# A change to a kernel

A Trainium2 kernel in raw Bass. Each change is traced through the code before it is run; then its result is given, and at the end why.

## The inputs

From the reference program:

~~~python
kernel_name = 'mk_seq_preln_d1_jaxref_r4_0dbe1c'
_drawn_inputs = setup_inputs
def setup_inputs(seed: int=0):
    np.random.seed(seed)
    _w = jnp.asarray
    def _L0_attn_setup():
        import jax, jax.numpy as jnp
        import numpy as np
        import math
        D_MODEL = 256
        NUM_HEADS = 16
        HEAD = D_MODEL // NUM_HEADS
        EPS = 1e-05
        def _layernorm(x, w, b):
            mean = jnp.mean(x, axis=-1, keepdims=True)
            var = jnp.var(x, axis=-1, keepdims=True)
            return (x - mean) * w / jnp.sqrt(var + EPS) + b
        key = jax.random.key(seed)
        ks = jax.random.split(key, 5)
        x = jax.random.normal(ks[0], (2, 512, D_MODEL), dtype=jnp.float32)
        wq = jax.random.uniform(ks[1], (NUM_HEADS, D_MODEL, HEAD), dtype=jnp.float32) * 0.02
        wk = jax.random.uniform(ks[2], (NUM_HEADS, D_MODEL, HEAD), dtype=jnp.float32) * 0.02
        wv = jax.random.uniform(ks[3], (NUM_HEADS, D_MODEL, HEAD), dtype=jnp.float32) * 0.02
        wo = jax.random.uniform(ks[4], (D_MODEL, D_MODEL), dtype=jnp.float32) * 0.02
        ln_w = jnp.ones((D_MODEL,), dtype=jnp.float32)
        ln_b = jnp.zeros((D_MODEL,), dtype=jnp.float32)
        return {'x': x, 'ln_w': ln_w, 'ln_b': ln_b, 'wq': wq, 'wk': wk, 'wv': wv, 'wo': wo}
    _L0_attn_in = _L0_attn_setup()
    def _L0_ffn_setup():
        import jax, jax.numpy as jnp
        import numpy as np
        B, T, E, C, H, G = (2, 512, 8, 256, 512, 16)
        key = jax.random.key(seed)
        ks = jax.random.split(key, 7)
        return {'hidden_states': jax.random.normal(ks[0], (B, T, C), jnp.float32), 'w_red': jax.random.normal(ks[1], (C, G), jnp.float32) * 0.02, 'wg': jax.random.normal(ks[2], (E, G), jnp.float32), 'W1': jax.random.normal(ks[3], (E, C, H), jnp.float32) * 0.02, 'b1': jax.random.normal(ks[4], (E, H), jnp.float32) * 0.02, 'W2': jax.random.normal(ks[5], (E, H, C), jnp.float32) * 0.02, 'b2': jax.random.normal(ks[6], (E, C), jnp.float32) * 0.02}
    _L0_ffn_in = _L0_ffn_setup()
    _d = {'L0_attn_x': _L0_attn_in['x'], 'L0_attn_ln_w': _L0_attn_in['ln_w'], 'L0_attn_ln_b': _L0_attn_in['ln_b'], 'L0_attn_wq': _L0_attn_in['wq'], 'L0_attn_wk': _L0_attn_in['wk'], 'L0_attn_wv': _L0_attn_in['wv'], 'L0_attn_wo': _L0_attn_in['wo'], 'L0_ffn_w_red': _L0_ffn_in['w_red'], 'L0_ffn_wg': _L0_ffn_in['wg'], 'L0_ffn_W1': _L0_ffn_in['W1'], 'L0_ffn_b1': _L0_ffn_in['b1'], 'L0_ffn_W2': _L0_ffn_in['W2'], 'L0_ffn_b2': _L0_ffn_in['b2']}
    _x0 = _d['L0_attn_x']
    _d['L0_attn_x'] = jax.random.normal(jax.random.fold_in(jax.random.key(seed), 1), (8, 1024, 256), dtype=_x0.dtype)
    del _x0
    return _d
def setup_inputs(seed=0):
    import zlib
    import numpy as np
    out = dict(_drawn_inputs(seed))
    spreads = {'L0_attn_ln_w': (1.0, 0.6), 'L0_attn_ln_b': (0.0, 0.404)}
    factors = {'L0_attn_wq': 8.0,
     'L0_attn_wk': 8.0,
     'L0_attn_wv': 8.0,
     'L0_attn_wo': 8.0,
     'L0_ffn_w_red': 7.83,
     'L0_ffn_wg': 7.818,
     'L0_ffn_W1': 7.767,
     'L0_ffn_b1': 64.0,
     'L0_ffn_W2': 7.547,
     'L0_ffn_b2': 200.0}
    for name, (base, spread) in spreads.items():
        noise = np.random.default_rng([zlib.crc32(name.encode()), seed]).standard_normal(out[name].shape)
        drawn = base * np.exp(spread * noise) if base else spread * noise
        out[name] = jnp.asarray(drawn.astype(out[name].dtype))
    for name, factor in factors.items():
        out[name] = (out[name] * factor).astype(out[name].dtype)
    return out
~~~

## The kernel

This version passes the check below. Parts that the changes do not touch are left out, as marked.

~~~python
from contextlib import ExitStack
import concourse.bass as bass
from concourse import mybir
P = 128
F32 = mybir.dt.float32
BF16 = mybir.dt.bfloat16
I32 = mybir.dt.int32
U32 = mybir.dt.uint32
ALU = mybir.AluOpType
ACT = mybir.ActivationFunctionType
X = mybir.AxisListType.X
B, S, D = 8, 1024, 256
H, HD = 16, 16
NTOK = B * S
DK = D // P
E, FF, RED = 8, 512, 16
FK = FF // P
EPS = 1e-5
CH = 512
CT = CH // P
NCH = NTOK // CH
PARTS = 3
GH = 4
GROUPS = B * H // GH
PAIRS = GROUPS // 2
ST = S // P
VW = 32
# ... lines 28 to 32 left out
REGION = NTOK + P
ROWW = D + 4
TILES = NTOK // P + E - 1
# ... lines 36 to 39 left out
def wait(eng, sem, value):
    if isinstance(value, int) and value <= 0:
        return
    eng.wait_ge(sem, value)
def wait_alone(eng, sem, value, passed):
    wait(eng, sem, value)
    if not isinstance(value, int):
        eng.sem_inc(passed, 1)
def load_stack(eng, stacks, group, blocks=range(6)):
    qparts, kparts, qst, kst, stack_in = stacks
    pair, h0 = group // 2, (group % 2) * GH * HD
    slot = group % STACKS
    heads = slice(h0, h0 + GH * HD)
    row = 0
    for part, times in Q_ROWS:
        for k in range(times):
# ... lines 56 to 58 left out
            eng.dma_start(qst[row:row + HD, slot].rearrange("e a h n -> e a (h n)"),
                          qparts[part, pair, group % 2].rearrange("a (e h) n -> e a (h n)", e=HD)
                          ).then_inc(stack_in[slot], 16)
            eng.dma_start(kst[row:row + HD, slot].rearrange("e h n -> e (h n)"),
                          kparts[k, pair, heads].rearrange("(e h) n -> e (h n)", e=HD)).then_inc(stack_in[slot], 16)
            row += HD
# ... lines 65 to 109 stand in the diff
            return ctx.enter_context(nc.sbuf_tensor(name, shape, dt))
        def sem(name):
            return ctx.enter_context(nc.semaphore(name))
        psum = ctx.enter_context(nc.psum_tensor("psum", [P, 8, 512], F32))
        c = dict(
            ident=sb("ident", [P, P]), identb=sb("identb", [P, P], BF16),
            mask=sb("mask", [P, P], BF16), below=sb("below", [P, P], BF16), ones=sb("ones", [P, P], BF16),
            lnw=sb("lnw", [P, DK]), lnb=sb("lnb", [P, DK]), minus_half=sb("minus_half", [P, CT]),
            counts=sb("counts", [P, E]), wr=sb("wr", [P, DK, E]), wo=sb("wo_sb", [P, DK, D]),
        )
        qst = sb("qst", [P, STACKS, 2, GH, CH], BF16)
        kst = sb("kst", [P, STACKS, GH, S], BF16)
# ... lines 122 to 130 stand in the diff
            mparts=sb("mparts", [P, 2, 4, GH * CT], BF16), mrest=sb("mrest", [P, 2, GH * CT]),
            mT=sb("mT", [PARTS * GH * CT, 2, P], BF16), causal=sb("causal", [P, S], BF16),
            masked_row=sb("masked_row", [P, 2, S], BF16), v_in=[sem(f"v_in{g}") for g in range(2)],
            causal_set=sem("causal_set"), v_columns_set=sem("v_columns_set"), pad_set=sem("pad_set"))
# ... lines 135 to 142 stand in the diff
        w2 = sb("w2_sb", [P, E * FK * D])
        b1s = sb("b1s", [P, E * FK])
        b2s = sb("b2s", [P, E * D])
        tile_row = sb("tile_row", [1, TILES], I32)
# ... lines 147 to 164 stand in the diff
            first[0](sp)
            second[0](sp)
            third[0](sp)
# ... lines 168 to 192 left out
def projections(nc, sem, psum, c, link, early, wo_in, x, ln_w, ln_b, wq, wk, wv, wo, w_red, wg,
                stacks, vrows, xz_dram):
    qparts, kparts, qst, kst, stack_in = stacks
    with ExitStack() as ctx:
        def sb(name, shape, dt=F32):
            return ctx.enter_context(nc.sbuf_tensor(name, shape, dt))
        ident, identb, mask, below, ones = c["ident"], c["identb"], c["mask"], c["below"], c["ones"]
# ... lines 200 to 226 left out
        router_in, router_dve, router_other = sem("router_in"), link["router_dve"], sem("router_other")
# ... lines 228 to 232 left out
        xz_out = link["xz_out"]
        turned, yT_ready = sem("turned"), sem("yT_ready")
        qk_ready, v_ready = sem("qk_ready"), sem("v_ready")
        part1, rest_ready, part2, part3 = sem("part1"), link["rest_ready"], sem("part2"), sem("part3")
# ... lines 237 to 239 left out
        def sync(sp):
# ... lines 241 to 244 left out
            def residual(i, u, load=True):
                wait(sp, xz_ready, lin(i, u, 2, 1, 1))
                sp.dma_start(xz_dram[lin(i, u, 2, 1)].rearrange("p (t d) -> p t d", d=D), xz[:, u]
                             ).then_inc(xz_out[u], 16)
                if load:
                    load_x(i + 1, u)
            def store(i, u, m):
                wait(sp, part3, lin(i, u, 2, 4, m + 1))
                pair = bass.ds(i + (m % 2) * B, 1)
                if m < 2:
                    for group in range(2):
                        dst = qparts[:, pair, group, u].rearrange("a o p n -> p (o a) n")
                        sp.dma_start(dst, parts[group * GH * HD:(group + 1) * GH * HD, u, m]).then_inc(parts_out[u], 16)
                else:
                    dst = kparts[:, pair, :, u * CH:(u + 1) * CH]
                    sp.dma_start(dst.rearrange("a o p n -> p (o a) n"), parts[:, u, m]).then_inc(parts_out[u], 16)
# ... lines 261 to 347 left out
        def vector(dve):
# ... lines 349 to 387 left out
            def normalised(i, u):
                wait(dve, rstd1_ready, lin(i, u, 2, 1, 1))
                wait(dve, yn_ready, lin(i, u, 2, 1, -1))
                for t in range(CT):
                    last = dve.tensor_scalar(z[:, u, t], xt[:, u, t], mv[:, u, t, 0:1], rstd1[:, u, t:t + 1],
                                             ALU.subtract, ALU.mult)
                last.then_inc(z_ready, 1)
            def residual(i, u):
# ... lines 396 to 431 left out
        def scalar(act):
# ... lines 433 to 453 left out
            def split(i, u, after=None, beyond=None):
# ... lines 455 to 457 left out
                def second(m):
                    wait(act, rest_ready, lin(i, u, 2, 4, m + 1))
                    act.activation(parts[:, u, m, 1], rest[:, m], ACT.Copy).then_inc(part2, 1)
# ... lines 461 to 494 left out
        def tensor(pe):
            pe.wait_ge(consts_set, 9)
            def turn_router():
                pe.wait_ge(router_dve, 4)
                pe.wait_ge(yT_ready, NCH)
# ... lines 500 to 548 left out
UNITS = [(0, j) for j in range(4)] + [(1, j) for j in range(8)]
NU = len(UNITS)
ITEMS = [(0, 0, 4), (1, 0, 4)] + [(i, h, 2) for i in (2, 3) for h in (0, 2)] + [
    (i, h, 1) for i in range(4, 8) for h in range(4)]
NI = len(ITEMS)
STACKS = 3
# ... lines 555 to 562 stand in the diff
PATTERN = ("FSFSSSFSWSFSSWFSSSFWSFSWFSSSFWSFSSFWSSFSWSFSSFSSFWSFSSSFWFSS"
           "SFWSFSSFSWFSSSW")
STREAM = [(0, 0, 1), (0, 1, 1), "m1", (0, 2, 1), (0, 3, 1), (1, 0, 1), (1, 1, 1), (1, 2, 1), (1, 3, 1), (2, 0,
          2), (2, 2, 1), (2, 3, 1), (3, 0, 4), (4, 0, 1), (4, 1, 1), (4, 2, 1), (4, 3, 1), (5, 0, 1), (5, 1,
          1), (5, 2, 1), (5, 3, 1), (6, 0, 1), (6, 1, 1), (6, 2, 1), (6, 3, 1), (7, 0, 1), (7, 1, 1), "m0",
          (7, 2, 1), (7, 3, 1), (8, 0, 1), (8, 1, 1), (8, 2, 1), (8, 3, 1), (9, 0, 1), (9, 1, 1), (9, 2, 1),
          (9, 3, 1), (10, 0, 2), (10, 2, 2), (11, 0, 4)]
# ... lines 570 to 576 stand in the diff
def whose(entry, group):
    return group + OWNER.get(entry, 0)
def number_steps():
    number = {}
    for group in range(-1, GROUPS):
        for entry in STREAM:
# ... lines 583 to 589 left out
def attention(nc, sem, psum, c, link, early, stacks, vrows, feed, tail, route, experts, resident, experts_in, wo_in):
    qparts, kparts, qst, kst, stack_in = stacks
    with ExitStack() as ctx:
        def sb(name, shape, dt=F32):
            return ctx.enter_context(nc.sbuf_tensor(name, shape, dt))
        identb, mask = c["identb"], c["mask"]
        vraw, vst, mneg, mparts, mrest, mT, causal, masked_row, v_in, causal_set, v_columns_set, pad_set = (
# ... lines 597 to 609 stand in the diff
                load_values(sp, early, vrows, group)
            def load_max(group, half):
# ... lines 612 to 622 stand in the diff
            for group in range(GROUPS):
# ... lines 624 to 630 stand in the diff
                if group + 2 < GROUPS:
# ... lines 632 to 652 stand in the diff
                wait(pool, pv_done, STRIPS * NU * (group - 1))
                wait(pool, v_in[group % 2], 16 * (group // 2 + 1))
                pool.tensor_copy(vst[:, group % 2].rearrange("p t (h w) -> p (t h) w", w=VW)[:, :, 0:HD],
                                 vraw[:, group % 2].rearrange("p t (h d) -> p (t h) d", d=HD)).then_inc(v_placed, 1)
# ... lines 657 to 668 left out
            def hide(group, n):
                wait(pool, step_taken, NUMBER[group, LAST_STEP[n]] + 1)
                part = pT[:, n % 3, :, 0:P]
                pool.affine_select(out=part, in_=part, compare_op=ALU.is_ge, fill=0.0, base=0,
                                   pattern=[[0, GH], [1, P]], channel_multiplier=-1).then_inc(masked, 1)
# ... lines 674 to 681 left out
            for group in range(GROUPS):
# ... lines 683 to 685 left out
                for kind in PATTERN:
                    if kind == "S":
                        entry = next(steps)
                        if entry in OWNER or entry != LAST_STEP[entry[0]]:
                            continue
# ... lines 691 to 706 stand in the diff
                act.dma_start(w2[:, e * FK * D:(e + 1) * FK * D].rearrange("p (k f) -> p k f", k=FK),
                              W2[e].rearrange("(k p) f -> p k f", p=P)).then_inc(experts_in, 16)
            def turned_max(group, half):
                number = NUMBER[group, "m%d" % half]
                wait(act, step_ready, STRIPS * (number + 1))
                wait(act, m_in[half], 16 * group)
                act.activation(mT[:, half], psum[0:PARTS * GH * CT, 4 + number % SB, 0:P], ACT.Copy
                               ).then_inc(step_taken, 1)
            def exponential(group, entry):
# ... lines 716 to 718 left out
                if h0 == 0:
                    wait(act, pv_done, STRIPS * (NU * group + n - 2))
                wait(act, step_ready, STRIPS * (number + 1))
                act.activation(pT[:, n % 3, h0:h0 + nh, 0:cols],
                               psum[:, 4 + number % SB, 0:nh * cols].rearrange("p (h n) -> p h n", h=nh), ACT.Exp,
                               scale=HD ** -0.5).then_inc(step_taken, 1)
            (W1, b1, W2, b2), (w1, b1s, w2, b2s) = experts, resident
            def load_biases():
                act.dma_start(b1s[:, :], b1.rearrange("e (k p) -> p (e k)", p=P), allow_slow_non_contiguous=True
                              ).then_inc(experts_in, 16)
                act.dma_start(b2s[:, :], b2.rearrange("(o e) f -> o (e f)", o=1).broadcast_to([P, E * D])
                              ).then_inc(experts_in, 16)
# ... lines 731 to 733 left out
            act.wait_ge(link["router_dve"], 10)
            for u in range(2):
                act.wait_ge(link["xz_out"][u], 16 * (NCH // 2))
                act.wait_ge(link["parts_out"][u], 96 * (NCH // 2))
                act.wait_ge(link["v_out"][u], 32 * (NCH // 2))
            unit = -LAG
            for group in range(GROUPS):
                steps = iter(STREAM)
                for kind in PATTERN:
                    if kind == "S":
                        entry = next(steps)
# ... lines 745 to 759 left out
        def vector(dve):
            def largest(fill):
# ... lines 762 to 767 left out
                if tile < MASKED_FROM:
                    wait(dve, filled, STRIPS * parts_upto(fill + 1))
                    src = flat[:, 0:n * cols].rearrange("p (h n) -> p h n", h=n) if tile < 2 else src[:, :, 0:cols]
                    dve.tensor_reduce(dst, src, X, ALU.max, negate=True).then_inc(drained, 1)
                else:
                    for a in range(n):
                        at0 = a * cols if tile < 2 else a * 512
                        wait(dve, filled, STRIPS * (parts_upto(fill) + (a + 1 if tile > 1 else n)))
                        dve.tensor_tensor_reduce(masked_row[:, buf, a * cols:(a + 1) * cols], flat[:, at0:at0 + cols],
                                                 causal[:, S - cols:S], -1.0, 3e38, ALU.add, ALU.min, dst[:, a:a + 1]
                                                 ).then_inc(drained, 1)
            dve.wait_ge(causal_set, 2)
# ... lines 780 to 790 stand in the diff
                tile, h0, n = ITEMS[k]
                slot = group % STACKS
                if fill % NI == 0:
                    wait(pe, stack_in[slot], 192 * (group // STACKS + 1))
# ... lines 795 to 816 left out
            def turn_max(group, half):
                number = NUMBER[group, "m%d" % half]
                wait(pe, m_split, 2 * group + half + 1)
                wait(pe, step_taken, number + 1 - SB)
                flat = mparts[:, half].rearrange("p a m -> p (a m)")
                for c0 in range(0, 4 * GH * CT, STRIP):
                    pe.matmul(psum[c0:c0 + STRIP, 4 + number % SB, 0:P], flat[:, c0:c0 + STRIP], identb[:, :],
                              start=True, stop=True).then_inc(step_ready, STRIPS * STRIP // (4 * GH * CT))
            def scores(group, entry):
                n, h0, nh = entry
                number = NUMBER[group, entry]
                slot = group % STACKS
# ... lines 829 to 832 left out
                wait(pe, step_taken, number + 1 - SB)
# ... lines 834 to 842 left out
            def weigh(unit):
# ... lines 844 to 848 left out
                if j == 0:
                    wait(pe, oT_ready, 2 * group + half)
                if j >= 4 * half:
                    wait(pe, masked, 8 * group + j + 1)
                else:
                    wait(pe, step_taken, NUMBER[group, LAST_STEP[n]] + 1)
                for h in range(GH):
                    pe.matmul(psum[32 * h:32 * h + 32, 7, CH - cols:CH], vst[:, group % 2, j, h * VW:(h + 1) * VW],
                              pT[:, n % 3, h, 0:cols], start=(j == 0), stop=(j == 4 * half + 3),
                              skip_group_check=True).then_inc(pv_done, 1)
            pe.wait_ge(pad_set, 1)
            pe.wait_ge(link["rest_ready"], 4 * NCH)
            for fill in range(LEAD):
                fill_buffer(fill)
                if fill == EARLY:
                    pe.wait_ge(link["v_copied"], 2 * NCH)
                    pe.wait_ge(link["router_dve"], 10)
# ... lines 866 to 868 left out
            pe.wait_ge(link["ones_set"], 1)
            fill, unit = LEAD, -LAG
            for group in range(GROUPS):
                steps = iter(STREAM)
                for kind in PATTERN:
                    if kind == "S":
                        entry = next(steps)
# ... lines 876 to 887 left out
            for unit in range(NU * GROUPS - LAG, NU * GROUPS):
                weigh(unit)
# ... lines 890 to 896 stand in the diff
    order, token, nobody, start, grid, ones8, jgrid, tables_set = (
        route[k] for k in ("order", "token", "nobody", "start", "grid", "ones8", "jgrid", "tables_set"))
    pool.iota(counts[:, :], pattern=[[REGION, E]], base=0, channel_multiplier=0,
              allow_small_or_imprecise_dtypes=True).then_inc(tables_set, 1)
    pool.iota(start[:, :], pattern=[[REGION, E]], base=0, channel_multiplier=0,
# ... lines 902 to 908 left out
    pool.iota(jgrid[:, :, :], pattern=[[1, TILES], [0, E]], base=0, channel_multiplier=0,
              allow_small_or_imprecise_dtypes=True).then_inc(tables_set, 1)
    pool.memset(ones8[:, :], 1.0).then_inc(tables_set, 1)
# ... lines 912 to 930 stand in the diff
def routing(nc, sem, psum, c, link, feed, tail, route, dealt, tile_row, tile_expert):
    with ExitStack() as ctx:
        def sb(name, shape, dt=F32):
            return ctx.enter_context(nc.sbuf_tensor(name, shape, dt))
        ident, below, ones, counts = c["ident"], c["below"], c["ones"], c["counts"]
        RU = 4
        rows = sb("rows", [P, RU, CT, ROWW])
# ... lines 938 to 949 left out
        slot = sb("slot", [P, RU, CT], I32)
# ... lines 951 to 953 left out
        upto = sb("upto", [1, E])
        behind = sb("behind", [1, TILES, E])
# ... lines 956 to 963 stand in the diff
            sem("stats_ready2"), sem("var_ready2"), sem("rstd_ready2"), sem("ve_ready2"))
        h_turned, hT_ready = sem("h_turned"), sem("hT_ready")
# ... lines 966 to 968 left out
        sent = link["sent"]
        ends_ready, nobody_out, pads_out = sem("ends_ready"), sem("nobody_out"), sem("pads_out")
        def over_chunks(one):
            for n in range(NCH + 2):
                one(n)
        def absent(n):
            return not 0 <= n < NCH
        def pad(eng, e):
# ... lines 977 to 993 stand in the diff
            for e in range(E // 2):
                pad(sp, e)
            sp.wait_ge(nobody_out, 16)
            sp.wait_ge(pads_out, 16 * E)
        def gpsimd(pool):
            def deviation(n):
# ... lines 1000 to 1003 left out
                pool.tensor_scalar(ve[:, n % 2], mv[:, n % 2, :, 1], EPS, None, ALU.add).then_inc(ve_ready, 1)
# ... lines 1005 to 1007 left out
            def deal(n):
# ... lines 1009 to 1011 left out
                for t in range(CT):
                    pool.indirect_dma_start(
                        out=dealt[:, :],
                        out_offset=bass.IndirectOffsetOnAxis(ap=slot[:, n % RU, t:t + 1].bitcast(U32), axis=0),
# ... lines 1016 to 1021 stand in the diff
            def turn_h(n):
                if absent(n):
# ... lines 1024 to 1026 left out
                act.activation(hT[:, n % 2], psum[:, 4:6], ACT.Copy).then_inc(hT_ready, 1)
# ... lines 1028 to 1043 left out
        def tensor(pe):
            def turn_h(n):
                if absent(n):
                    return
                wait(pe, route["x1_ready"], n + 1)
# ... lines 1049 to 1079 left out
            def one(n):
                if n == 1:
                    pe.wait_ge(link["step_taken"], len(NUMBER))
# ... lines 1083 to 1092 stand in the diff
        def vector(dve):
            def summed(n):
                if absent(n):
                    return
                own = rows[:, n % RU]
                wait(dve, wo_ready, n + 1)
                wait(dve, feed["xz_in"][n % RESIDUALS], 16 * (n // RESIDUALS + 1))
                wait(dve, sent[n % RU], 16 * CT * (n // RU))
                dve.tensor_tensor(own[:, :, 0:D], psum[:, 2 * (n % 2):2 * (n % 2) + 2].rearrange("p b (t d) -> p (b t) d", d=D), feed["xz"][:, n % RESIDUALS],
                                  ALU.add).then_inc(x1_ready, 1)
            def statistics(n):
                if absent(n):
                    return
                own = rows[:, n % RU]
                wait(dve, x1_ready, n + 1)
# ... lines 1108 to 1115 left out
            BEFORE, STEPS = 3, 7
            def stepwise(n, taken):
                def then(ins):
                    nonlocal taken
                    taken += 1
                    ins.then_inc(step, 1)
                    wait(dve, step, STEPS * n + taken)
                return then
            def choose(n):
# ... lines 1125 to 1127 left out
                then = stepwise(n, 0)
# ... lines 1129 to 1140 left out
            def deal_out(n):
                if absent(n):
                    return
                then = stepwise(n, BEFORE)
                own = rows[:, n % RU]
# ... lines 1146 to 1150 left out
                then(dve.tensor_tensor(place[:, :, :], psum[:, 7, 0:CT * E].rearrange("p (t e) -> p t e", e=E),
                                       counts[:, :].rearrange("p (o e) -> p o e", o=1).broadcast_to([P, CT, E]),
                                       ALU.add))
                dve.tensor_scalar(token[:, :], token[:, :], float(CH), None, ALU.add)
                then(dve.tensor_tensor(first[:, :, :], place[:, :, :], chosen[:, :, :], ALU.mult))
                dve.tensor_tensor(counts[:, :], psum[:, 7, CT * E:CT * E + E], counts[:, :], ALU.add)
                then(dve.tensor_reduce(best[:, :], first[:, :, :], X, ALU.add))
# ... lines 1158 to 1170 stand in the diff
                nonlocal done
                done += 1
                ins.then_inc(step, 1)
                dve.wait_ge(step, done)
            dve.wait_ge(slot_ready, NCH)
# ... lines 1176 to 1180 left out
            then(dve.tensor_tensor_scan(upto[:, :], ones8[:, :], ntiles[:, :], 0.0, ALU.mult, ALU.add))
            def each(a):
                return a.rearrange("p (o e) -> p o e", o=1).broadcast_to([1, TILES, E])
            then(dve.tensor_tensor(behind[:, :, :], each(upto[:, :]), jgrid[:, :, :], ALU.is_le))
            then(dve.tensor_reduce(ej[:, :], behind[:, :, :], X, ALU.add))
            then(dve.tensor_tensor(behind[:, :, :], behind[:, :, :], each(ntiles[:, :]), ALU.mult))
# ... lines 1187 to 1198 stand in the diff
            return ctx.enter_context(nc.sbuf_tensor(name, shape, dt))
        TU = 8
        rows = sb("rows_m", [P, TU, ROWW])
        hn = sb("hn_m", [P, 2, D])
        hT = sb("hT_m", [P, 2, DK, P])
        w1t = early["vst"].rearrange("p g t n -> p g (t n)")
        warm = early["mrest"][:, 0, 0:1]
# ... lines 1206 to 1212 stand in the diff
        up_ready, pre_ready, gelu_ready = sem("up_ready"), sem("pre_ready"), sem("gelu_ready")
        down_ready, w1_ready = sem("down_ready"), sem("w1_ready")
        o1_ready, orow_ready = sem("o1_ready"), sem("orow_ready")
        sent = [sem(f"sent_m{u}") for u in range(TU)]
        def over_tiles(eng, tile):
# ... lines 1218 to 1221 left out
        def entry(eng, table, i, u, most):
            return eng.value_load(table[0:1, bass.ds(lin(i, u, TU, 1), 1)], min_val=0, max_val=most)
        def sync(sp):
            def tile(i, u):
                wait(sp, orow_ready, lin(i, u, TU, 1, 1 - TU))
                row = entry(sp, tile_row, i, u, E * REGION)
                sp.dma_start(rows[:, u], dealt[bass.ds(row, P), :]).then_inc(row_in[u], 16)
            sp.wait_ge(link["tiles_set"], 2)
            for dealt_chunks in link["sent"]:
                sp.wait_ge(dealt_chunks, 16 * CT * NCH // 4)
            over_tiles(sp, tile)
        def gpsimd(pool):
            passed = sem("pool_passed4")
            def tile(i, u):
                wait_alone(pool, orow_ready, lin(i, u, TU, 1, 1), passed)
                pool.indirect_dma_start(
                    out=out, out_offset=bass.IndirectOffsetOnAxis(ap=token[:, u].bitcast(U32), axis=0),
                    in_=orow[:, u], in_offset=None, bounds_check=NTOK - 1, oob_is_err=False).then_inc(sent[u], 16)
            over_tiles(pool, tile)
            for u in range(TU):
                pool.wait_ge(sent[u], 16 * len(range(u, TILES, TU)))
        def vector(dve):
            dve.wait_ge(experts_in, WEIGHTS)
            dve.wait_ge(link["tiles_set"], 2)
            def normed(i, u):
# ... lines 1247 to 1249 left out
                wait(dve, row_in[u4], lin(i + u // TU, 0, 1, 16, 16))
                wait(dve, h_turned, n - 1)
                dve.tensor_scalar(hn[:, u % 2], rows[:, u4, 0:D], rows[:, u4, D + 2:D + 3], rows[:, u4, D + 3:D + 4],
                                  ALU.subtract, ALU.mult).then_inc(h_ready, 1)
# ... lines 1254 to 1264 left out
            def tile(i, u):
# ... lines 1266 to 1275 left out
                dve.scalar_tensor_tensor(out=orow[:, u], in0=o1[:, u % 2], scalar=rows[:, u, D:D + 1], in1=rows[:, u, 0:D],
                                         op0=ALU.mult, op1=ALU.add).then_inc(orow_ready, 1)
# ... lines 1278 to 1281 left out
        def scalar(act):
            def turned_h(i, u):
                if beyond(i, u):
                    return
                wait(act, h_turned, lin(i, u, TU, 1, 1))
                act.activation(hT[:, u % 2], psum[:, u % 2, 0:DK * P].rearrange("p (k n) -> p k n", k=DK), ACT.Copy
                               ).then_inc(hT_ready, 1)
            def fetch(i, u):
# ... lines 1290 to 1292 left out
                wait(act, up_ready, lin(i, u, TU, 1, -1))
                act.activation(w1t[:, u % 2], w1[:, bass.ds(e * (DK * FF), DK * FF)], ACT.Copy).then_inc(w1_ready, 1)
            def gelu(i, u):
                if beyond(i, u):
                    return
                wait(act, pre_ready, lin(i, u, TU, 1, 1))
                wait(act, down_ready, lin(i, u, TU, 1, -1))
# ... lines 1300 to 1304 left out
            act.wait_ge(experts_in, WEIGHTS)
            act.activation(warm, b1s[:, 0:1], ACT.Gelu)
            act.wait_ge(link["tiles_set"], 2)
# ... lines 1308 to 1357 left out
def kernel(**inputs):
# ... lines 1359 to 1363 left out
    for name in _INS:
# ... lines 1365 to 1372 left out
        args.append(nc.dram_tensor(name + "_in", a.shape, mybir.dt.from_np(a.dtype), kind="ExternalInput").ap())
    args.append(nc.dram_tensor("out", (NTOK, D), F32, kind="ExternalOutput").ap())
# ... lines 1375 to 1377 left out
~~~

## The check

Each version is built for the chip and then run in the instruction-level simulator with its race detector on. The run must end, and the outputs must be finite and agree with the reference within bounds. A version can fail by a data race, a semaphore race, a deadlock, NaN or inf, wrong values, a read of memory that it has not written, or a refusal by the build. The simulator fills memory that was never written with NaN and refuses most reads of bytes that still belong to an earlier tile. The race detector takes semaphore waits and drains, with what follows from them, as order. Queue order serves between TensorE's matmuls and transposes, except in the row-tile case below; on another engine it does not order a compute instruction's write after an earlier compute instruction's read, whatever the distance. It also counts as data races, when nothing orders them, two engines on one PSUM bank and 32-partition quadrant, reads included; two matmuls from different row tiles of one tiling mode into one bank and quadrant; and two Pool instructions in which different Q7 cores both read or both write the same 16 partitions, the cores being counted from each operand's start partition. A wait on an engine's compute instruction covers its earlier compute instructions. Most reads of SBUF or PSUM bytes last written under another tensor's name are refused, padding included.

## Change 1, to the kernel above

~~~diff
--- before.py
+++ after.py
@@ -65,45 +65,60 @@
 def load_values(eng, early, vrows, group):
     src = vrows[group // 2, :, (group % 2) * GH * HD:(group % 2 + 1) * GH * HD]
     eng.dma_start(early["vraw"][:, group % 2], src.rearrange("(t p) n -> p t n", p=P)).then_inc(early["v_in"][group % 2], 16)
-def feed_views(feed, n):
-    slot, part = (GROUPS + n % FEEDS // 2) % STACKS, n % 2
-    views = []
-    for stack in (feed["kst"][:, slot].rearrange("p h n -> p (h n)"),
-                  feed["qst"][:, slot].rearrange("p a h n -> p (a h n)")):
-        views.append(stack.bitcast(F32)[:, part * DK * CH:(part + 1) * DK * CH].rearrange("p (k n) -> p k n", k=DK))
-    return views
+def feed_view(feed, n):
+    slot, part = (GROUPS + n // 4) % STACKS, n % 4
+    stack = (feed["kst"][:, slot].rearrange("p h n -> p (h n)") if part < 2 else
+             feed["qst"][:, slot].rearrange("p a h n -> p (a h n)"))
+    return stack.bitcast(F32)[:, part % 2 * DK * CH:(part % 2 + 1) * DK * CH].rearrange("p (k n) -> p k n", k=DK)
 def load_attention(eng, feed, n):
-    at, rs = feed_views(feed, n)
-    tokens = slice(n % 2 * CH, (n % 2 + 1) * CH)
-    for k in range(DK):
-        heads = feed["attn"][n // 2 + k * B].rearrange("(h w) n -> h w n", w=VW)
-        eng.dma_start(at[:, k], heads[:, 0:HD, tokens]).then_inc(feed["at_in"][n % FEEDS], 16)
-        inverse = feed["inverse"][n // 2 + k * B, :, tokens].rearrange("h (x n) -> h x n", x=1)
-        eng.dma_start(rs[:, k], inverse.broadcast_to([H // 2, HD, CH])).then_inc(feed["at_in"][n % FEEDS], 16)
+    heads = feed["attn"][n].rearrange("(h w) k n -> h w (k n)", w=VW)
+    eng.dma_start(feed_view(feed, n), heads[:, 0:HD]).then_inc(feed["at_in"][n % FEEDS], 16)
 def load_residual(eng, feed, n):
     eng.dma_start(feed["xz"][:, n % RESIDUALS], feed["residual"][n].rearrange("p (t d) -> p t d", d=D)
                   ).then_inc(feed["xz_in"][n % RESIDUALS], 16)
-def load_sums(eng, tail, pair):
+def store_sums(eng, tail, group, half):
+    wait(eng, tail["oT_ready"], 2 * group + half + 1)
+    eng.dma_start(tail["sum_rows"][group, half], tail["oT"][HD:P:VW, (2 * group + half) % RING]
+                  ).then_inc(tail["sums_out"], 16)
+def load_sums(eng, tail, group):
+    wait(eng, tail["sums_out"], 32 * (group + 1))
+    wait(eng, tail["rsum_ready"], group - 1)
+    eng.dma_start(tail["sums"][:, group % 2], tail["sum_rows"][group].rearrange("a h (b n) -> (a h b) n", n=SUMS)
+                  ).then_inc(tail["sums_in"], 16)
+def inverted(eng, tail, group):
+    wait(eng, tail["sums_in"], 16 * (group + 1))
+    wait(eng, tail["rsum_out"], 16 * (group - 1))
+    eng.reciprocal(tail["rsum"][:, group % 2], tail["sums"][:, group % 2]).then_inc(tail["rsum_ready"], 1)
+def store_inverted(eng, tail, group):
+    wait(eng, tail["rsum_ready"], group + 1)
+    eng.dma_start(tail["inverse"][group].rearrange("a h (b n) -> (a h b) n", n=SUMS), tail["rsum"][:, group % 2]
+                  ).then_inc(tail["rsum_out"], 16)
+def load_inverted(eng, tail, group):
+    wait(eng, tail["rsum_out"], 16 * (group + 1))
+    wait(eng, tail["normal"], 2 * group)
     for half in range(2):
-        wait(eng, tail["oT_out"][half], 32 * (pair + 1))
-    wait(eng, tail["rsum_ready"], pair - 1)
-    heads = tail["attn"][pair].rearrange("(h w) (b n) -> h w b n", w=VW, n=GH * HD)
-    eng.dma_start(tail["sums"][:, pair % 2], heads[:, HD]).then_inc(tail["sums_in"], 16)
-def inverted(eng, tail, pair):
-    wait(eng, tail["sums_in"], 16 * (pair + 1))
-    wait(eng, tail["rsum_out"], 16 * (pair - 1))
-    eng.reciprocal(tail["rsum"][:, pair % 2], tail["sums"][:, pair % 2]).then_inc(tail["rsum_ready"], 1)
-def store_inverted(eng, tail, pair):
-    wait(eng, tail["rsum_ready"], pair + 1)
-    eng.dma_start(tail["inverse"][pair].rearrange("h (b n) -> (h b) n", n=GH * HD), tail["rsum"][:, pair % 2]
-                  ).then_inc(tail["rsum_out"], 16)
+        inverse = tail["inverse"][group, half].rearrange("h (x n) -> h x n", x=1)
+        eng.dma_start(tail["spread"][:, half], inverse.broadcast_to([GH, VW, CH])
+                      ).then_inc(tail["spread_in"], 16)
+def normalised(eng, tail, group):
+    wait(eng, tail["spread_in"], 32 * (group + 1))
+    for half in range(2):
+        own = tail["oT"][:, (2 * group + half) % RING]
+        eng.tensor_tensor(own, own, tail["spread"][:, half], ALU.mult).then_inc(tail["normal"], 1)
+def store_attention(eng, tail, group):
+    pair, rows = group // 2, slice(group % 2 * GH * VW, (group % 2 + 1) * GH * VW)
+    for half in range(2):
+        wait(eng, tail["normal"], 2 * group + half + 1)
+        eng.dma_start(tail["attn"][2 * (pair % B) + half, rows, pair // B], tail["oT"][:, (2 * group + half) % RING]
+                      ).then_inc(tail["oT_out"][(2 * group + half) % RING], 16)
 def build(nc, x, ln_w, ln_b, wq, wk, wv, wo, w_red, wg, W1, b1, W2, b2, out):
     qparts = nc.dram_tensor("qparts", (PARTS, PAIRS, 2, 2, HD * GH, CH), BF16, kind="Internal").ap()
     kparts = nc.dram_tensor("kparts", (PARTS, PAIRS, P, S), BF16, kind="Internal").ap()
     vrows = nc.dram_tensor("vrows", (PAIRS, S, H // 2 * HD), F32, kind="Internal").ap()
     xz_dram = nc.dram_tensor("xz_dram", (NCH, P, CT * D), F32, kind="Internal").ap()
-    attn_dram = nc.dram_tensor("attn_dram", (PAIRS, H // 2 * VW, S), F32, kind="Internal").ap()
-    rsum_dram = nc.dram_tensor("rsum_dram", (PAIRS, H // 2, S), F32, kind="Internal").ap()
+    attn_dram = nc.dram_tensor("attn_dram", (NCH, H // 2 * VW, DK, CH), F32, kind="Internal").ap()
+    sums_dram = nc.dram_tensor("sums_dram", (GROUPS, 2, GH, CH), F32, kind="Internal").ap()
+    rsum_dram = nc.dram_tensor("rsum_dram", (GROUPS, 2, GH, CH), F32, kind="Internal").ap()
     dealt = nc.dram_tensor("dealt", (E * REGION + P, ROWW), F32, kind="Internal").ap()
     with ExitStack() as ctx:
         def sb(name, shape, dt=F32):
@@ -122,9 +137,11 @@
         stack_in = [sem(f"stack_in{g}") for g in range(STACKS)]
         wo_in = sem("wo_in")
         feed = dict(at_in=[sem(f"at_in{u}") for u in range(FEEDS)], xz_in=[sem(f"xz_in{u}") for u in range(RESIDUALS)],
-                    attn=attn_dram, inverse=rsum_dram, residual=xz_dram, qst=qst, kst=kst)
-        tail = dict(oT_out=[sem(f"oT_out{half}") for half in range(2)], sums_in=sem("sums_in"),
-                    rsum_ready=sem("rsum_ready"), rsum_out=sem("rsum_out"), attn=attn_dram, inverse=rsum_dram)
+                    attn=attn_dram, residual=xz_dram, qst=qst, kst=kst)
+        tail = dict(oT_out=[sem(f"oT_out{u}") for u in range(RING)], sums_out=sem("sums_out"), sums_in=sem("sums_in"),
+                    rsum_ready=sem("rsum_ready"), rsum_out=sem("rsum_out"), spread_in=sem("spread_in"),
+                    normal=sem("normal"), attn=attn_dram, sum_rows=sums_dram,
+                    inverse=rsum_dram)
         stacks = qparts, kparts, qst, kst, stack_in
         early = dict(
             vraw=sb("vraw", [P, 2, ST, GH * HD]), vst=sb("vst", [P, 2, ST, GH * VW]), mneg=sb("mneg", [P, 2, 2, GH * CT]),
@@ -135,8 +152,10 @@
         link = dict(
             ones_set=sem("ones_set"), rest_ready=sem("rest_ready"), v_copied=sem("v_copied"), router_dve=sem("router_dve"),
             parts_out=[sem(f"parts_out{u}") for u in range(2)], v_out=[sem(f"v_out{u}") for u in range(2)],
-            xz_out=[sem(f"xz_out{u}") for u in range(2)], step_taken=sem("step_taken"), oT_ready=sem("oT_ready"),
+            xz_out=[sem(f"xz_out{u}") for u in range(2)], step_taken=sem("step_taken"), pv_done=sem("pv_done"),
+            oT_ready=sem("oT_ready"),
             sent=[sem(f"sent{u}") for u in range(4)], tiles_set=sem("tiles_set"))
+        tail["oT_ready"] = link["oT_ready"]
         first = projections(nc, sem, psum, c, link, early, wo_in, x, ln_w, ln_b, wq, wk, wv, wo, w_red, wg,
                             stacks, vrows, xz_dram)
         w1 = sb("w1_sb", [P, E * DK * FF])
@@ -147,18 +166,19 @@
         tile_expert = sb("tile_expert", [1, TILES], I32)
         experts_in = sem("experts_in")
         feed["xz"] = sb("xz_r", [P, RESIDUALS, CT, D])
-        tail["oT"] = sb("oT", [P, 2, CH])
-        tail["sums"] = sb("sums", [P, 2, GH * HD])
-        tail["rsum"] = sb("rsum", [P, 2, GH * HD])
-        route = dict(aT=sb("aT", [P, 2, DK, CH]), order=sb("order", [P, CT, E]), token=sb("token", [P, CT]),
+        tail["oT"] = sb("oT", [P, RING, CH])
+        tail["spread"] = sb("spread", [P, 2, CH])
+        tail["sums"] = sb("sums", [P, 2, SUMS])
+        tail["rsum"] = sb("rsum", [P, 2, SUMS])
+        route = dict(order=sb("order", [P, CT, E]), token=sb("token", [P, CT]),
                      nobody=sb("nobody", [P, ROWW]), start=sb("start", [1, E]), grid=sb("grid", [1, E, NTOK // P]),
                      ones8=sb("ones8", [1, E]), jgrid=sb("jgrid", [1, TILES, E]), tables_set=sem("tables_set"),
-                     aT_ready=sem("aT_ready"), wo_ready=sem("wo_ready"), x1_ready=sem("x1_ready"))
+                     wo_ready=sem("wo_ready"), x1_ready=sem("x1_ready"))
         second = attention(nc, sem, psum, c, link, early, stacks, vrows, feed, tail, route, (W1, b1, W2, b2),
                            (w1, b1s, w2, b2s), experts_in, wo_in)
         third = routing(nc, sem, psum, c, link, feed, tail, route, dealt, tile_row, tile_expert)
         fourth = mlp(nc, sem, psum, link, early, c["ident"], experts_in, w1, w2, b1s, b2s, tile_row, tile_expert,
-                     route["aT"], dealt, out)
+                     tail["oT"], dealt, out)
         block = ctx.enter_context(nc.Block())
         @block.sync
         def _(sp):
@@ -555,8 +575,9 @@
 SB = 3
 STRIPS = P // STRIP
 MASKED_FROM = 0
-FEEDS, RESIDUALS = 6, 4
-EAGER, INVERT_LAST = 4, 2
+FEEDS, RESIDUALS = 12, 4
+RING, SUMS = 5, CH * GH * 2 // P
+INVERT_LAST, NORMAL_LAST = 2, 5
 AHEAD = 2
 def columns(c, j):
     return CH - max(0, j - 4 * c) * P
@@ -570,7 +591,7 @@
 OWNER = {"m0": 1, "m1": 0}
 ITEM_ORDER = [0, 21, 3, 13, 14, 1, 15, 10, 11, 2, 4, 5, 8, 19, 12, 17, 20, 16, 9, 7, 18, 6]
 LEAD, LAG = 22, 2
-PLACE, INVERT, EARLY = 3, 2, 15
+PLACE, INVERT, EARLY, NORMAL = 3, 15, 15, 2
 HEADS_OF = [ITEMS[k][2] if ITEMS[k][0] >= MASKED_FROM else 1 for k in ITEM_ORDER]
 def parts_upto(fill):
     return fill // NI * sum(HEADS_OF) + sum(HEADS_OF[:fill % NI])
@@ -597,13 +618,13 @@
             early[k] for k in ("vraw", "vst", "mneg", "mparts", "mrest", "mT", "causal", "masked_row", "v_in", "causal_set",
                                "v_columns_set", "pad_set"))
         pT = sb("pT", [P, 3, GH, CH])
-        oT, oT_out, attn_dram = tail["oT"], tail["oT_out"], tail["attn"]
+        oT, oT_out = tail["oT"], tail["oT_out"]
         v_placed = sem("v_placed")
         m_in = [sem(f"m_in{half}") for half in range(2)]
         filled, drained = sem("filled"), sem("drained")
         m_chain, m_split = sem("m_chain"), sem("m_split")
         step_ready, step_taken = sem("step_ready"), link["step_taken"]
-        masked, pv_done, oT_ready = sem("masked"), sem("pv_done"), link["oT_ready"]
+        masked, pv_done, oT_ready = sem("masked"), link["pv_done"], link["oT_ready"]
         def sync(sp):
             def load_v(group):
                 wait(sp, v_placed, group - 1)
@@ -612,11 +633,6 @@
                 wait(sp, step_taken, NUMBER[group, "m%d" % half] + 1)
                 dst = qst[KROWS:MROWS, group % STACKS, half]
                 sp.dma_start(dst.rearrange("a h (t n) -> a (h t) n", n=P), mT[:, half]).then_inc(m_in[half], 16)
-            def store(group, half):
-                wait(sp, oT_ready, 2 * group + half + 1)
-                rows = slice(group % 2 * GH * VW, (group % 2 + 1) * GH * VW)
-                sp.dma_start(attn_dram[group // 2, rows, half * CH:(half + 1) * CH], oT[:, half]
-                             ).then_inc(oT_out[half], 16)
             for half in range(2):
                 if OWNER["m%d" % half]:
                     load_max(0, half)
@@ -624,7 +640,7 @@
                 if not OWNER["m1"]:
                     load_max(group, 1)
                 if group:
-                    store(group - 1, 1)
+                    store_sums(sp, tail, group - 1, 1)
                 if group + 1 < GROUPS:
                     wait(sp, pv_done, STRIPS * NU * group)
                     load_v(group + 1)
@@ -632,21 +648,25 @@
                     load_stack(sp, stacks, group + 2)
                 else:
                     sp.wait_ge(pv_done, STRIPS * NU * group)
-                    sp.wait_ge(tail["rsum_out"], 16 * (B + 2))
-                    for n in range(EAGER):
-                        if n // 2 == group - (GROUPS - 2):
-                            load_attention(sp, feed, n)
+                    for u in range(RING):
+                        sp.wait_ge(tail["oT_out"][u], 16 * len(range(u, 4 * (B + 4), RING)))
+                    for n in range(4):
+                        load_attention(sp, feed, 4 * (group + 2 - GROUPS) + n)
+                        if group + 2 == GROUPS:
                             load_residual(sp, feed, n)
-                if group % 2 == 0 and group:
-                    load_sums(sp, tail, group // 2 - 1)
-                if group % 2 and group > 1:
-                    store_inverted(sp, tail, group // 2 - 1)
-                store(group, 0)
+                store_sums(sp, tail, group, 0)
+                if group:
+                    load_sums(sp, tail, group - 1)
+                if group > 1:
+                    store_attention(sp, tail, group - 2)
                 if group + 1 < GROUPS:
                     for half in range(2):
                         if OWNER["m%d" % half]:
                             load_max(group + 1, half)
-            store(GROUPS - 1, 1)
+                if group:
+                    store_inverted(sp, tail, group - 1)
+                    load_inverted(sp, tail, group - 1)
+            store_sums(sp, tail, GROUPS - 1, 1)
         def gpsimd(pool):
             pool.wait_ge(v_columns_set, 2)
             def place(group):
@@ -691,16 +711,20 @@
                         half, j = UNITS[entry[0]]
                         if j >= 4 * half:
                             hide(group, entry[0])
+                        if entry[0] == NORMAL and group > 1:
+                            normalised(pool, tail, group - 2)
                         if entry[0] == PLACE and group + 1 < GROUPS:
                             place(group + 1)
                     elif kind == "F":
                         after_fill(fill)
                         fill += 1
+            normalised(pool, tail, GROUPS - 2)
         def scalar(act):
             def evacuate(group, half):
                 wait(act, pv_done, STRIPS * (NU * group + (4, NU)[half]))
-                wait(act, oT_out[half], 16 * group)
-                act.activation(oT[:, half], psum[:, 7], ACT.Copy).then_inc(oT_ready, 1)
+                m = 2 * group + half
+                wait(act, oT_out[m % RING], 16 * (m // RING))
+                act.activation(oT[:, m % RING], psum[:, 7], ACT.Copy).then_inc(oT_ready, 1)
             def load_expert(e):
                 act.dma_start(w1[:, e * DK * FF:(e + 1) * DK * FF].rearrange("p (k f) -> p k f", k=DK),
                               W1[e].rearrange("(k p) f -> p k f", p=P)).then_inc(experts_in, 16)
@@ -780,11 +804,8 @@
             for fill in range(NI * GROUPS):
                 largest(fill)
                 group, k = divmod(fill - LEAD, NI)
-                if group > 1 and group % 2 and k == INVERT:
-                    inverted(dve, tail, group // 2 - 1)
-            inverted(dve, tail, PAIRS - 2)
-            for n in range(AHEAD):
-                weighted(dve, feed, route, n)
+                if group > 0 and k == INVERT:
+                    inverted(dve, tail, group - 1)
         def tensor(pe):
             def fill_buffer(fill):
                 group, k, buf = fill // NI, ITEM_ORDER[fill % NI], fill % 2
@@ -890,7 +911,7 @@
             pe.wait_ge(drained, NI * GROUPS)
             pe.wait_ge(wo_in, 16)
             for n in range(AHEAD):
-                times_wo(pe, psum, c, route, n)
+                times_wo(pe, psum, c, feed, route, n)
         return sync, gpsimd, vector, scalar, tensor
 def routing_tables(pool, c, route):
     counts = c["counts"]
@@ -912,19 +933,15 @@
     pool.memset(nobody[:, :], 0.0).then_inc(tables_set, 1)
     pool.wait_ge(tables_set, 8)
     pool.memset(nobody[:, D + 1:D + 2], float(NOWHERE)).then_inc(tables_set, 1)
-def weighted(dve, feed, route, n):
-    wait(dve, feed["at_in"][n % FEEDS], 64 * (n // FEEDS + 1))
-    at, rs = feed_views(feed, n)
-    wait(dve, route["wo_ready"], n - 1)
-    dve.tensor_tensor(route["aT"][:, n % 2], at, rs, ALU.mult).then_inc(route["aT_ready"], 1)
-def times_wo(pe, psum, c, route, n, tiles=(0, 1, 2, 3)):
+def times_wo(pe, psum, c, feed, route, n, tiles=(0, 1, 2, 3)):
+    at = feed_view(feed, n)
     if tiles[0] == 0:
-        wait(pe, route["aT_ready"], n + 1)
+        wait(pe, feed["at_in"][n % FEEDS], 16 * (n // FEEDS + 1))
         wait(pe, route["x1_ready"], n - 1)
     for t in tiles:
         for k in range(DK):
             mm = pe.matmul(psum[:, 2 * (n % 2) + t // 2, (t % 2) * D:(t % 2 + 1) * D],
-                           route["aT"][:, n % 2, k, t * P:(t + 1) * P], c["wo"][:, k],
+                           at[:, k, t * P:(t + 1) * P], c["wo"][:, k],
                            start=(k == 0), stop=(k == DK - 1))
     if tiles[-1] == CT - 1:
         mm.then_inc(route["wo_ready"], 1)
@@ -956,8 +973,7 @@
         ej = sb("ej", [1, TILES])
         cj = sb("cj", [1, TILES])
         rj = sb("rj", [1, TILES])
-        rk = sb("rk", [1, TILES])
-        aT_ready, wo_ready, x1_ready = route["aT_ready"], route["wo_ready"], route["x1_ready"]
+        wo_ready, x1_ready = route["wo_ready"], route["x1_ready"]
         order, token, nobody, start, grid, ones8, jgrid, tables_set = (
             route[k] for k in ("order", "token", "nobody", "start", "grid", "ones8", "jgrid", "tables_set"))
         stats_ready, var_ready, rstd_ready, ve_ready = (
@@ -977,17 +993,25 @@
             row = eng.value_load(ends[0:1, e:e + 1], min_val=0, max_val=E * REGION)
             eng.dma_start(dealt[bass.ds(row, P), :], nobody[:, :]).then_inc(pads_out, 16)
         def sync(sp):
-            for n in range(EAGER, NCH):
-                wait(sp, aT_ready, n + 1 - FEEDS)
-                if n == EAGER + 3:
-                    store_inverted(sp, tail, PAIRS - 1)
-                if n // 2 == B - 1:
-                    sp.wait_ge(tail["rsum_out"], 16 * PAIRS)
-                load_attention(sp, feed, n)
+            load_sums(sp, tail, GROUPS - 1)
+            store_attention(sp, tail, GROUPS - 2)
+            for n in range(RESIDUALS, NCH):
                 wait(sp, x1_ready, n + 1 - RESIDUALS)
                 load_residual(sp, feed, n)
-                if n == EAGER + 1:
-                    load_sums(sp, tail, PAIRS - 1)
+                ahead = n + 4
+                if ahead == 8:
+                    sp.wait_ge(link["pv_done"], STRIPS * NU * GROUPS)
+                if ahead == NCH - 2:
+                    for u in range(RING):
+                        sp.wait_ge(tail["oT_out"][u], 16 * len(range(u, 2 * GROUPS, RING)))
+                if ahead < NCH:
+                    wait(sp, wo_ready, ahead + 1 - FEEDS)
+                    load_attention(sp, feed, ahead)
+                if n == RESIDUALS + INVERT_LAST:
+                    store_inverted(sp, tail, GROUPS - 1)
+                    load_inverted(sp, tail, GROUPS - 1)
+                if n == RESIDUALS + NORMAL_LAST:
+                    store_attention(sp, tail, GROUPS - 1)
             sp.wait_ge(tables_set, 9)
             sp.dma_start(dealt[E * REGION:E * REGION + P, :], nobody[:, :]).then_inc(nobody_out, 16)
             sp.wait_ge(ends_ready, 1)
@@ -1016,6 +1040,8 @@
                         in_=rows[:, n % RU, t], in_offset=None).then_inc(sent[n % RU], 16)
             def one(n):
                 deviation(n - 1)
+                if n == NORMAL_LAST:
+                    normalised(pool, tail, GROUPS - 1)
                 deal(n - 2)
             over_chunks(one)
         def scalar(act):
@@ -1083,10 +1109,10 @@
                     pe.wait_ge(link["oT_ready"], 2 * GROUPS)
                 ahead = n < AHEAD or absent(n)
                 if not ahead:
-                    times_wo(pe, psum, c, route, n, (0, 1))
+                    times_wo(pe, psum, c, feed, route, n, (0, 1))
                 turn_h(n - 1)
                 if not ahead:
-                    times_wo(pe, psum, c, route, n, (2, 3))
+                    times_wo(pe, psum, c, feed, route, n, (2, 3))
                 rank(n - 2)
                 logits(n - 1)
             over_chunks(one)
@@ -1158,13 +1184,11 @@
                 dve.tensor_copy(slot[:, n % RU], best[:, :]).then_inc(slot_ready, 1)
             def one(n):
                 choose(n - 2)
-                if n + 1 >= AHEAD and not absent(n + 1):
-                    weighted(dve, feed, route, n + 1)
                 statistics(n - 1)
                 summed(n)
                 deal_out(n - 2)
                 if n == INVERT_LAST:
-                    inverted(dve, tail, PAIRS - 1)
+                    inverted(dve, tail, GROUPS - 1)
             over_chunks(one)
             done = STEPS * NCH
             def then(ins):
@@ -1187,12 +1211,12 @@
             then(dve.tensor_reduce(cj[:, :], behind[:, :, :], X, ALU.add))
             then(dve.tensor_tensor(rj[:, :], jgrid[:, :, 0], cj[:, :], ALU.subtract))
             then(dve.tensor_scalar(rj[:, :], rj[:, :], float(P), None, ALU.mult))
-            then(dve.tensor_scalar(rk[:, :], ej[:, :], float(REGION), None, ALU.mult))
-            then(dve.tensor_tensor(rj[:, :], rj[:, :], rk[:, :], ALU.add))
+            then(dve.tensor_scalar(cj[:, :], ej[:, :], float(REGION), None, ALU.mult))
+            then(dve.tensor_tensor(rj[:, :], rj[:, :], cj[:, :], ALU.add))
             dve.tensor_scalar(tile_row[:, :], rj[:, :], float(E * REGION), None, ALU.min).then_inc(link["tiles_set"], 1)
             dve.tensor_scalar(tile_expert[:, :], ej[:, :], float(E - 1), None, ALU.min).then_inc(link["tiles_set"], 1)
         return sync, gpsimd, vector, scalar, tensor
-def mlp(nc, sem, psum, link, early, ident, experts_in, w1, w2, b1s, b2s, tile_row, tile_expert, weighted_rows, dealt,
+def mlp(nc, sem, psum, link, early, ident, experts_in, w1, w2, b1s, b2s, tile_row, tile_expert, attention_rows, dealt,
         out):
     with ExitStack() as ctx:
         def sb(name, shape, dt=F32):
@@ -1206,7 +1230,7 @@
         pre = sb("pre", [P, 2, FK, P])
         gT = sb("gT", [P, 2, FK, P])
         o1 = sb("o1", [P, 2, D])
-        orow = weighted_rows.rearrange("p a k n -> p (a k n)").rearrange("p (u d) -> p u d", d=D)
+        orow = attention_rows[:, 0:TU * D // CH].rearrange("p a n -> p (a n)").rearrange("p (u d) -> p u d", d=D)
         token = sb("token_m", [P, TU, 1], I32)
         row_in = [sem(f"row_in{u}") for u in range(TU)]
         h_ready, h_turned, hT_ready = sem("h_ready3"), sem("h_turned3"), sem("hT_ready3")
~~~

### Trace

1. Hunks in order.
   - `feed_view` replaces `feed_views`, with one fp32 view of a kst or qst slot per chunk.
   - `load_attention` becomes one DMA of `attn[n]`.
   - New per-group helpers: `store_sums`, `load_sums`, `inverted`, `store_inverted`, `load_inverted`, `normalised`, `store_attention`. They use the DRAM tensors `sums_dram` and `rsum_dram`, and the reshaped `attn_dram`.
   - `build`: semaphores `oT_out[0..4]`, `sums_out`, `spread_in`, `normal`, and `pv_done` moved into `link`. oT has 5 slots, spread is new, sums and rsum are [P,2,32], and aT is gone.
   - Constants: FEEDS 12, RING 5, SUMS 32, INVERT 15, NORMAL 2, NORMAL_LAST 5.
   - Attention sync, gpsimd, scalar and vector are rescheduled. The DVE tail after the fill loop is removed.
   - `times_wo` reads the feed view directly.
   - Routing sync, gpsimd, tensor and vector are rescheduled. rk is replaced by cj.
   - mlp: `orow` now aliases oT.

2. Views. kst per slot is 4*1024 bf16 = 8192 bytes = 2048 fp32, so `part % 2` picks [0:1024] or [1024:2048]. qst per slot is 2*4*512 bf16, the same size. Chunks 0-3 use slot 32%3 = 2, chunks 4-7 slot 0, chunks 8-11 slot 1, chunks 12-15 slot 2. Is slot 2 free at iteration 30? It held group 29, and `sp.wait_ge(pv_done, STRIPS * NU * group)` with group = 30 covers groups 0-29. At iteration 31, slot 0 held group 30 and the same line covers it. Slot 1 held group 31, and the `ahead == 8` wait on `STRIPS * NU * GROUPS` covers that. Chunk 12 reuses chunk 0's bytes after `wo_ready` >= 1. These close.

3. Shapes. SUMS = 512*4*2/128 = 32, and (a h b) = 2*4*16 = 128 partitions; the merge is uniform because the DRAM is contiguous. `oT[HD:P:VW]` names partitions 16, 48, 80, 112, the sum row of each head. `heads[:, 0:HD]` has 8*16*1024 elements against 128*2*512. Matmul operands stay fp32 in SBUF, and the Pool multiply has only SBUF operands, so PSUM is not touched by Pool.

4. Counts on `sums_out`. At SP iteration g the order is `store_sums(g-1,1)`, `store_sums(g,0)`, `load_sums(g-1)`. The wait is for 32*g while 32*g+16 has been issued. For g = 1 the value 32 could be made of the first and third stores, with the second outstanding. The Trainium skill warns that two DMAs in flight on one semaphore can satisfy such a count early, and that completion is not FIFO per issuing engine. This is a possible race. The printed passing code already has a like count: `inverted(pair)` waits `16 * (pair - 1)` on `rsum_out` after `store_inverted(pair - 1)` was issued. That suggests that the check may not report this form when one queue issues both, though it does not make it safe.

5. `attn_dram` reads. Chunk n reads pairs n//2 and n//2+8. Chunks 0-7 reach group 23, and the waits `len(range(u, 48, RING))` cover outputs m < 48. Chunks 8-13 reach group 29. SP has passed `oT_ready` >= 64, so Act has waited for outputs up to 63-5 = 58. Chunk 13 needs m = 57 and m = 59, and the full wait comes only at `ahead == NCH - 2` = 14. So no `oT_out` wait covers m = 59 before chunk 13's read: a second possible race, late in the run.

6. oT ring. Output m = 2g+1 needs the store of 2g-4 (group g-2, half 0), which is issued in iteration g after `load_sums(g-1)` and needs Pool's `normalised(g-2)` at entry 2 of group g. That needs `load_inverted(g-2)`, at the end of SP iteration g-1. This advances for middle groups, provided that DVE inverts every group.

7. Which groups does DVE invert? NI is 2 + 4 + 16 = 22 and LEAD is 22. The loop is `for fill in range(NI * GROUPS)`, so fill goes 0..703. `group, k = divmod(fill - LEAD, NI)`:
   - fill 0: (-1, 0), none. fill 37: (0, 15), refused by `group > 0`.
   - fill 59: (1, 15), `inverted(0)`.
   - fill 367: 345 = 15*22+15, `inverted(14)`.
   - fill 697: 675 = 30*22+15, `inverted(29)`.
   - fill 703: 681 = 30*22+21, the end of the loop.
   
   Group 31 never appears here, so the loop calls `inverted` for 0..29 only.

8. Is group 30 inverted elsewhere? The removed line `inverted(dve, tail, PAIRS - 2)` stood right after the loop, where the old code completed the last but one item. The hunk now goes directly to `def tensor(pe)`. The routing vector's `one(n)`, printed in full, calls only `inverted(dve, tail, GROUPS - 1)` at n = 2, which is group 31. Pool's `normalised` is a multiply and does not increment `rsum_ready`. So no printed call handles group 30.

9. Follow SP at its iteration 31. `load_sums(30)` waits `rsum_ready` >= 29, met by 30 inversions, and brings `sums_in` to 16*31 = 496. `store_attention(29)` needs `normal` >= 60: Pool does `normalised(29)` at group 31, met. Then `store_inverted(sp, tail, 30)` waits `rsum_ready` >= 31. The count stands at 30.

10. Can the 31st increment still come? DVE leaves the attention phase and enters routing. `summed(0)` needs `wo_ready` 1 and `xz_in[0]`; chunk 0 was loaded in iteration 30. Even if DVE reaches n = 2, `inverted(31)` first waits `sums_in` >= 16*32 = 512. The last 16 come from `load_sums(sp, tail, GROUPS - 1)`, in routing's SP code behind the blocked wait. DVE waits for SP and SP waits for DVE. Pool also stays at its final `normalised(GROUPS - 2)`, wanting `spread_in` >= 992 with only 960.

11. Could the order of phases free SP? SP runs `first[0](sp)`, `second[0](sp)`, `third[0](sp)` in order on one stream, so `load_sums(31)` cannot pass the wait. No schedule avoids the cycle.

12. Remaining places. `cj` is read by the `rj` subtraction before it is overwritten, and `then` waits between steps. `orow` takes oT slots 0-3: TU*D/CH = 4, and 2048 fp32 fits 8*256.

13. Weighing. The cycle over group 30's missing reciprocal is certain on every schedule. The `sums_out` count is a possible semaphore race met earlier, and chunk 13 a possible data race, but both concern DMAs of one queue, a form that the passing code also contains. The forecast is a hang: SP at `rsum_ready` >= 31, Pool at `spread_in` >= 992.

Verdict before the run: it deadlocks (chance of passing: 3 in 100).

### Result

The version failed with a semaphore race.

~~~text
SemaphoreRace: SP (I-386) waits for semaphore $125 sums_out >= 32, which can be met by SP (I-361) (incremented it to 16), SP (I-367) (incremented it to 32) and also by SP (I-367) (incremented it to 32), SP (I-384) (incremented it to 48): on hardware the wait may pass after either.
~~~

## Trying a fix

Step 4 found it: SP's wait `sums_out >= 32` (I-386, group 0) follows the third store, I-384, whose increment can stand in for I-361's. The load must precede `store_sums(group, 0)`. Steps 7 and 8 give one more fault, group 30's reciprocal, mended too, and step 5 a doubt about chunk 13's read, for which a wait is added.

~~~diff
--- before.py
+++ after.py
@@ -655,7 +655,7 @@
                         if group + 2 == GROUPS:
                             load_residual(sp, feed, n)
-                store_sums(sp, tail, group, 0)
                 if group:
                     load_sums(sp, tail, group - 1)
+                store_sums(sp, tail, group, 0)
                 if group > 1:
                     store_attention(sp, tail, group - 2)
@@ -807,4 +807,5 @@
                 if group > 0 and k == INVERT:
                     inverted(dve, tail, group - 1)
+            inverted(dve, tail, GROUPS - 2)
         def tensor(pe):
             def fill_buffer(fill):
@@ -1002,7 +1003,7 @@
                 if ahead == 8:
                     sp.wait_ge(link["pv_done"], STRIPS * NU * GROUPS)
-                if ahead == NCH - 2:
+                if ahead in (NCH - 4, NCH - 2):
                     for u in range(RING):
-                        sp.wait_ge(tail["oT_out"][u], 16 * len(range(u, 2 * GROUPS, RING)))
+                        sp.wait_ge(tail["oT_out"][u], 16 * len(range(u, 4 * (B + ahead // 2 + 1), RING)))
                 if ahead < NCH:
                     wait(sp, wo_ready, ahead + 1 - FEEDS)
~~~

Every `sums_out` wait now counts all stores issued so far. Group 30 gets its reciprocal after the fills, while SP's iteration 31 needs no later DVE work. Before chunk 12 the ring waits cover outputs below 60, whose stores are already issued, and before chunk 14 all 64. No memory is added. The remaining risk is a left-out line that relied on the removed DVE products for order, or a fault hidden behind this early race. Chance of passing: 78 in 100.

The patched version passed the check.

The run confirms that the three hunks together pass; the patched version was not run on a chip. It cures the shared count, and gives up issuing `store_sums(sp, tail, group, 0)` before SP waits for the older stores. The need for the added `inverted(dve, tail, GROUPS - 2)` rests on the code.

## Why change 1 failed

The rule: an increment that a wait did not count is safe when it is ordered after the wait or after the counted increments. The store of group 1, half 0, was ordered after neither, since its waits say nothing of the earlier stores' completion.

Before the change, `load_sums(sp, tail, group // 2 - 1)` stood ahead of `store(group, 0)`, so each `oT_out[half]` wait found exactly its own stores issued.

A chip would be exposed too. The Trainium skill's DMA page says that two DMAs in flight on one semaphore can fill a count early. By its rule for k, a store whose slowest dim is 4 heads uses 4 engines, so 12 of its 16 increments post at once. Three such stores give 36 before any row has landed, and `load_sums` could read stale `sums_dram` rows.

The trace in hindsight. Step 4 discounted the count with "the check may not report this form when one queue issues both". The analogy with `rsum_out` was taken as leniency without proof. The stated check exempts no queue, and why the older `rsum_out` count passed is not settled by the printed lines.

Step 13 then ranked the hang first. SP meets this wait in iteration 1, the hang only in iteration 31, and the ambiguity is in the program whatever the timing.

Steps 7 to 11 hold on the printed lines. The patched version has the missing reciprocal, so that hang was never run.

Step 5 shows only that no `oT_out` wait covers output m = 59 before chunk 13's read, not that nothing orders the two. The patched version waits for all outputs below 60 before it loads chunk 12. The check never named a race there.

To carry over. When several DMAs are counted on one shared semaphore, add up every increment that can come before each wait passes. Treat a surplus one as a fault unless it is ordered after the wait or after the counted ones, even when the same queue issues all of them. Rank such an early wait ahead of a hang that comes only in a late iteration.
